# A change to a kernel

A Trainium2 kernel in raw Bass. Each change is traced through the code before it is run; then its result is given, and at the end why.

## The inputs

From the reference program:

~~~python
kernel_name = 'mk_flamingo_gated_d1_seqx_r8_3ce19a'
~~~

The reference program's inputs, by name, type and shape:

~~~text
x: float32 [64, 64, 128]
ctx_1024: float32 [64, 64, 128]
mask_Bx1xS2_if1: int32 [64, 1, 64]
g_xattn: float32 [1]
g_ffn: float32 [1]
L0_xattn_Wq: float32 [128, 128]
L0_xattn_bq: float32 [128]
L0_xattn_Wk: float32 [128, 128]
L0_xattn_bk: float32 [128]
L0_xattn_Wv: float32 [128, 128]
L0_xattn_bv: float32 [128]
L0_xattn_Wo: float32 [128, 128]
L0_xattn_bo: float32 [128]
L0_ffn_W1: float32 [8, 128, 512]
L0_ffn_b1: float32 [8, 512]
L0_ffn_W2: float32 [8, 512, 128]
L0_ffn_b2: float32 [8, 128]
L0_ffn_Wr: float32 [128, 8]
L0_ffn_br: float32 [8]
~~~

## The kernel

This version passes the check below. Parts that the changes do not touch are left out, as marked.

~~~python
import math
from contextlib import ExitStack
import numpy as np
import concourse.bass as bass
from concourse import mybir
F32 = mybir.dt.float32
F16 = mybir.dt.float16
I32 = mybir.dt.int32
ALU = mybir.AluOpType
ACT = mybir.ActivationFunctionType
AX = mybir.AxisListType
PE_ENGINE, SP_ENGINE = mybir.EngineType.PE, mybir.EngineType.SP
P = 128
B, S, D = 64, 64, 128
H, HD = 16, 8
T = B * S // P
NE, FF = 8, 512
FC = FF // P
NS = T + NE - 1
NA = 4
STK = 32
ROW_MASK = 25
MASKED = -60000.0
SCALE = 1.0 / math.sqrt(HD)
EPS = 1e-5
OUT_OF_RANGE = 8192
RING = 4
GOT = 20
W_SCALE = 64.0
QX = D + NE
ROW = 144
R_LOGIT, R_MEAN, R_VAR, R_STD, R_GATE, R_ID = 128, 136, 137, 138, 139, 140
CAP = 33 * P
SORTED = NE * CAP + P
GRP = 4
CHUNKS = ((0, 4), (4, 8), (8, 16), (16, 24), (24, 32))
GROUPS = ((0, 6), (6, 13), (13, 20), (20, 27), (27, 32))
EARLY = 2
SPLIT = GROUPS[EARLY][1]
N1 = math.ceil((SPLIT * P - NE * (P - 1)) / P)
N2 = NS - N1
PACK = 8
W1N, W2N = math.ceil(N1 / PACK), math.ceil(N2 / PACK)
F0 = SPLIT + 14
STEPS = F0 + NS + 3
FRING = 20
C_ID, C_COS, C_SIN, C_IOTA, C_REV, C_POW, C_EPS, C_OCT, NCF = 0, 128, 136, 144, 184, 192, 193, 194, 202
K_ID, K_TRI, K_ONE, K_EXP, K_SEL, K_BASE, NCH = 0, 128, 256, 384, 1408, 2432, 2440
def constants():
    f = np.zeros((P, NCF), np.float32)
    h = np.zeros((P, NCH), np.float16)
    r = np.arange(P)
    f[:, C_ID:C_ID + P] = np.eye(P)
    half = HD // 2
    div = np.exp(np.arange(half, dtype=np.float32) * np.float32(-(math.log(10000.0) / half)))
    ang = (np.arange(S, dtype=np.float32)[:, None] * div[None, :]).astype(np.float32)
    cos, sin = np.cos(ang.astype(np.float64)), np.sin(ang.astype(np.float64))
    c = np.repeat(cos, 2, axis=1)
    s = np.stack([-sin, sin], axis=-1).reshape(S, HD)
    f[:, C_COS:C_COS + HD] = np.tile(c, (P // S, 1))
    f[:, C_SIN:C_SIN + HD] = np.tile(s, (P // S, 1))
    f[:, C_IOTA:C_IOTA + NS] = np.arange(NS)[None, :]
    f[:, C_REV:C_REV + NE] = NE - np.arange(NE)[None, :]
    f[:, C_POW] = -0.5
    f[:, C_EPS] = EPS
    f[:, C_OCT:C_OCT + PACK] = 8.0 ** np.arange(PACK)[None, :]
    h[:, K_ID:K_ID + P] = np.eye(P)
    h[:, K_TRI:K_TRI + P] = r[:, None] < r[None, :]
    h[:, K_ONE:K_ONE + P] = 1
    e = h[:, K_EXP:K_EXP + NE * P].reshape(P, NE, P)
    for i in range(NE):
        e[i, i, :] = 1
        e[32 + i, i, :] = 1
    sel = h[:, K_SEL:K_SEL + 8 * P].reshape(P, 8, P)
    for j in range(8):
        for hh in range(2):
            sel[2 * j + hh, j, S * hh:S * hh + S] = -1
    h[:, K_BASE:K_BASE + NE] = (CAP // P) * np.arange(NE)[None, :]
    ids = (P * np.arange(T)[None, :] + r[:, None]).astype(np.int32)
    return f, h, ids
def wait(eng, sem, n):
    if n > 0:
        eng.wait_ge(sem, n)
def alone(eng, passed):
    eng.sem_inc(passed, 1)
def build(nc, x, ctx_t, mask, g_x, g_f, Wq, bq, Wk, bk, Wv, bv, Wo, bo, W1, W1r, W2, b2, Wr, br,
          x_t, WoN, const_f, const_h, const_i, rows, out):
    stack = ExitStack()
    with stack:
        def sb(name, shape, dt=F32):
            return stack.enter_context(nc.sbuf_tensor(name, shape, dt))
        def sem(name):
            return stack.enter_context(nc.semaphore(name))
        cf = sb("cf", [P, NCF])
        ch = sb("ch", [P, NCH], F16)
        ids = sb("ids", [P, T], I32)
        ident = cf[:, C_ID:C_ID + P]
        cos_t = cf[:, C_COS:C_COS + HD]
        sin_t = cf[:, C_SIN:C_SIN + HD]
        ident_h = ch[:, K_ID:K_ID + P]
        tri_h = ch[:, K_TRI:K_TRI + P]
        ones_h = ch[:, K_ONE:K_ONE + P]
        exp_h = ch[:, K_EXP:K_EXP + NE * P].rearrange("p (e n) -> p e n", e=NE)
        sel_h = ch[:, K_SEL:K_SEL + 8 * P].rearrange("p (j n) -> p j n", j=8)
        base_h = ch[:, K_BASE:K_BASE + NE]
        pick = exp_h[:, 0, :]
        avg = sb("avg", [P, P])
        wq_t = sb("wq_t", [P, D])
        wk_t = sb("wk_t", [P, D])
        wr_n = sb("wr_n", [P, NE])
        wqx = sb("wqx", [P, QX])
        wkv = sb("wkv", [P, 2 * D])
        id_wr = sb("id_wr", [P, QX])
        wo_t = sb("wo_t", [P, D])
        wo_n = sb("wo_n", [P, D])
        wo_x = sb("wo_x", [P, QX])
        bq_bc = sb("bq_bc", [P, D])
        bk_f = sb("bk_f", [P, D])
        bk_h = sb("bk_h", [P, D], F16)
        bv_bc = sb("bv_bc", [P, D])
        bo_col = sb("bo_col", [P, 1])
        c_tmp = sb("c_tmp", [P, D])
        c_col = sb("c_col", [P, 3])
        c_bc = sb("c_bc", [P, D])
        c_h = sb("c_h", [P, QX], F16)
        gates = sb("gates", [P, 2])
        tg = sb("tg", [P, 2])
        warm = sb("warm", [P, 2])
        mask_i = sb("mask_i", [P, T], I32)
        mask_f = sb("mask_f", [P, T])
        mask_s = sb("mask_s", [P, T])
        mask_b = sb("mask_b", [P, T])
        br_bc = sb("br_bc", [P, NE])
        w1_f = sb("w1_f", [P, 2, FF])
        w1_h = sb("w1_h", [P, NE, FF], F16)
        w1_l = sb("w1_l", [P, NE, FF], F16)
        w2_f = sb("w2_f", [P, NE, FC, D])
        w1_r = sb("w1_r", [P, 2, FF])
        b2_f = sb("b2_f", [P, D])
        b2_h = sb("b2_h", [P, D], F16)
        x_all = sb("x_all", [P, T, ROW])
        x_int = x_all[:, :, :].bitcast(I32)
        xt_all = sb("xt_all", [P, T, P])
        ct_all = sb("ct_all", [P, T, P])
        st6 = sb("st6", [P, 2, 6])
        mv = sb("mv", [P, T, 2])
        rvar = sb("rvar", [P, T, 1])
        rstd = sb("rstd", [P, T, 1])
        qk = sb("qk", [P, 2, 2 * D])
        rot = sb("rot", [P, 2, 2 * D])
        rot_s = sb("rot_s", [P, 2, 2 * D])
        WIN = 2 * H * STK + 8
        stk = sb("stk", [P, 2, WIN], F16)
        kT = sb("kT", [P, 2, NA, P], F16)
        qT = sb("qT", [P, RING, NA, P], F16)
        kbd = sb("kbd", [P, RING, 2, 2 * NA, 2, S], F16)
        vx = sb("vx", [P, RING, 2, 8, 32])
        mx = sb("mx", [P, 2, P], F16)
        mxT = sb("mxT", [P, 2, P], F16)
        pr = sb("pr", [P, 2, 8, 2, S])
        rden = sb("rden", [P, 2, H])
        on = sb("on", [P, 2, D])
        onT = sb("onT", [P, 2, P])
        st6b = sb("st6b", [P, 2, 6])
        rvar2 = sb("rvar2", [P, T, 1])
        logit = sb("logit", [P, T, NE])
        lmax = sb("lmax", [P, T])
        ldif = sb("ldif", [P, T, NE])
        lexp = sb("lexp", [P, T, NE])
        lsum = sb("lsum", [P, T])
        gate = sb("gate", [P, T])
        eq = sb("eq", [P, T, NE])
        cand = sb("cand", [P, T, NE])
        cmax = sb("cmax", [P, T])
        oh = sb("oh", [P, T + len(GROUPS) + 1, NE], F16)
        place = sb("place", [P, T, NE])
        dest_i = sb("dest_i", [P, T], I32)
        end_i = sb("end_i", [P, NE], I32)
        end_f = sb("end_f", [P, 2, NE])
        n_f = sb("n_f", [P, NE])
        n_i = sb("n_i", [P, 2, 2, NE], I32)
        full = sb("full", [P, 2, NE])
        base = sb("base", [P, 2, 2, 4 + NE])
        started = sb("started", [P, NE + 1])
        done = sb("done", [P, NE])
        room = sb("room", [P, NE - 1])
        jump = sb("jump", [P, 2, NE - 1])
        te_c = sb("te_c", [1, (W1N + W2N) * PACK, NE - 1])
        te_q = sb("te_q", [1, W1N + W2N, PACK, NE - 1])
        off_c = sb("off_c", [1, NS, NE - 1])
        te_w = sb("te_w", [1, W1N + W2N], I32)
        first = sb("first", [1, NS])
        off_f = sb("off_f", [1, 2, NS])
        off_i = sb("off_i", [1, NS], I32)
        blank = sb("blank", [P, ROW])
        blank_i = blank[:, :].bitcast(I32)
        got = sb("got", [P, GOT, ROW])
        got_i = got[:, :, :].bitcast(I32)
        z = sb("z", [P, 2, D])
        gT = sb("gT", [P, 2, 2, P], F16)
        hT = sb("hT", [P, 2, FC, P])
        fin = sb("fin", [P, FRING, D])
        ps = [stack.enter_context(nc.psum_tensor(f"ps{i}", [P, 1024], F32)) for i in range(4)]
        bank = [ps[i // 2][:, 512 * (i % 2):512 * (i % 2) + 512] for i in range(8)]
        ps_st = ps[0]
        ps_s = ps[1]
        ps_onT = bank[4][:, 0:P]
        ps_op = bank[4][:, P:P + QX]
        ps_rank = bank[4][:, 272:272 + 8 * NE]
        ps_end = bank[4][:, 344:344 + NE]
        ps_stk = bank[5].bitcast(F16)
        ps_mx = bank[5].bitcast(F16)[:, 0:P]
        ps_q = bank[6][:, 0:D]
        ps_lx = bank[6][:, D:QX]
        ps_qx = bank[6][:, 0:QX]
        ps_kv = bank[6][:, 2 * D:4 * D]
        ps_o = bank[7][:, 0:2 * P]
        s_wq, s_wkv, s_wr, s_const, s_cf, s_mk, s_qb, s_kb, s_vo, s_late, s_bld, s_ids = (sem(n) for n in (
            "wq_loaded", "wkv_loaded", "wr_loaded", "const16_loaded", "const32_loaded", "mask_loaded", "query_bias_loaded",
            "key_bias_loaded", "output_weights_loaded", "late_weights_loaded", "expert_biases_loaded", "ids_loaded"))
        s_x = [sem(f"x_loaded{c}") for c in range(len(CHUNKS))]
        s_xt = [sem(f"columns_loaded{c}") for c in range(len(CHUNKS))]
        s_w1ld = [sem(f"w1_loaded{i}") for i in range(2)]
        s_w2ld, s_w1c, s_w1hi, s_w1lo = (sem(n) for n in ("w2_loaded", "w1_last_row_taken_off", "w1_hi_made", "w1_lo_made"))
        (s_avg, s_kz, s_z0, s_z1, s_bq, s_mn, s_mb, s_means, s_wc, s_ks, s_tg, s_prep, s_c, s_cs, s_bh, s_idc,
         s_blank, s_oh0, s_wow) = (sem(n) for n in (
             "averager_made", "kbd_zeroed", "biases_zeroed", "stacks_zeroed", "key_bias_split", "mask_steps", "mask_made",
# ... lines 228 to 231 left out
        s_wox, s_const2, s_idw, s_zb = sem("output_router_made"), sem("selectors_loaded"), sem("identity_copied"), sem("expert_biases_zeroed")
        kbd_ld = [sem(f"kbd_loaded{i}") for i in range(RING)]
        (bn_s, bn_a, rv1, rs1, qkv_done, qe_ev, lx_ev, k_ev, v_ev, rope1, rope2, rope_done, hi_done, lo_done, mrow,
         stk_done, kT_ev, qT_ev, s_done, mx_done, mxT_done, mxT_ev, st_done, p_rdy, pv_done, rden_done,
         on_done, onT_done, onT_ev, op_done, x2_done, bn2_s, bn2_a) = (sem(n) for n in (
             "stats", "mean_var", "var_eps", "rstd_made", "projected", "q_scaled", "router_part_copied", "k_copied", "v_copied",
# ... lines 238 to 259 left out
        def chunk_of(t):
            return next(c for c, (a, b) in enumerate(CHUNKS) if a <= t < b)
        def heads(a, first, n):
            return a[:, first:first + n * STK].rearrange("p (h r) -> p h r", r=STK)
        def q_stack(par):
            return heads(stk[:, par, :], 0, H)
        def k_stack(par):
            return heads(stk[:, par, :], H * STK + 8, H)
        def over_h(a, n):
            return a.rearrange("p (o d) -> p o d", o=1).broadcast_to([P, n, HD])
        def pipeline(step):
            for i in range(STEPS):
                step(i)
        def live(t):
            return 0 <= t < T
        def tile(u):
            return 0 <= u < NS
        def t_bank(u):
            return 6 if u < 4 else 6 + u % 2
        def y_bank(u):
            return 5 if u < 4 else (5, 0)[u % 2]
        def pair(u):
            return (u + N1 % 2) // 2
        def pair_count(u, ring):
            return 16 * sum(1 for v in range(NS) if pair(v) % ring == pair(u) % ring and pair(v) <= pair(u))
        def out_step(u):
            return F0 + 5 + u // 2 if u < 3 else min(max(SCATTER_AT) - 2 + u, STEPS - 1)
        def used(which, u):
            return max((v + 1 for v in range(u) if which(v) == which(u)), default=0)
        def sum_at(g):
            return (GROUPS[g][0] if g < len(GROUPS) else T) + g
        def oh_at(g):
            return slice(sum_at(g) + 1, sum_at(g + 1))
        GROUP_AT = {b - 1 + 6: g for g, (a, b) in enumerate(GROUPS)}
        STATS_AT = {i: (4 + 2 * i, 5 + 2 * i) if i < 4 else (i + 8,) for i in range(T - 8)}
        RSTD_AT = {1: 1, 3: 2, 7: 3, 11: 4, 15: 5, 19: 6, 23: 7}
        SCATTER_AT = {**{i: 1 for i in (*range(15, 21), *range(22, 32))}, 32: 4, 36: 3, 37: 2, 38: 2, 41: 3, 42: 2}
        EXPERT_AT = {4 + 3 * e: e for e in range(NE)}
        block = stack.enter_context(nc.Block())
        @block.sync
        def _(sp):
            sp.dma_start(wq_t[:, :], Wq).then_inc(s_wq, 16)
            sp.dma_start(wr_n[:, :], Wr).then_inc(s_wr, 16)
            a, b = CHUNKS[0]
            sp.dma_start(x_all[:, a:b, 0:D], x_d[:, a:b, :]).then_inc(s_x[0], 16)
            sp.dma_start(wk_t[:, :], Wk).then_inc(s_wkv, 16)
            sp.dma_start(mask_i[:, :], mask).then_inc(s_mk, 16)
# ... lines 307 to 311 left out
            a, b = CHUNKS[1]
            sp.dma_start(x_all[:, a:b, 0:D], x_d[:, a:b, :]).then_inc(s_x[1], 16)
            sp.dma_start(wo_t[:, :], Wo).then_inc(s_vo, 16)
            sp.dma_start(wo_n[:, :], WoN).then_inc(s_vo, 16)
# ... lines 316 to 320 left out
            a, b = CHUNKS[2]
            sp.dma_start(x_all[:, a:b, 0:D], x_d[:, a:b, :]).then_inc(s_x[2], 16)
            def rows_of(c):
                a, b = CHUNKS[c]
                sp.dma_start(x_all[:, a:b, 0:D], x_d[:, a:b, :]).then_inc(s_x[c], 16)
            def columns_of(c):
                a, b = CHUNKS[c]
                sp.dma_start(xt_all[:, a:b, :], xt_d[:, a:b, :]).then_inc(s_xt[c], 16)
            def context_of(c):
                a, b = CHUNKS[c]
                sp.dma_start(ct_all[:, a:b, :], ct_d[:, a:b, :]).then_inc(s_xt[c], 16)
            def step(i):
                t = i - 1
                if live(t):
                    s, par = t % RING, t % 2
                    sp.wait_ge(kT_ev, t + 1)
                    alone(sp, sp_passed)
                    if t < RING:
                        sp.wait_ge(s_kz if t < 2 else s_kz2, 1)
                        alone(sp, sp_passed)
                    wait(sp, st_done, t - RING + 1)
                    alone(sp, sp_passed)
                    for g in range(4):
                        r = slice(STK * g, STK * g + STK)
                        sp.dma_start(kbd[r, s, g // 2, :, g % 2, :],
                                     kT[r, par, :, :].rearrange("p a (b k) -> p (a b) k", b=2)).then_inc(kbd_ld[s], 16)
                if i in (3, 9, 15):
                    columns_of(2 + (i - 3) // 6)
# ... lines 349 to 367 left out
            def row_tile(t, slot, offset):
                wait(sp, f_fin, t - GOT + 1)
                alone(sp, sp_passed)
                if t >= GOT:
                    u = t - GOT
                    sp.wait_ge(f_st[pair(u) % (FRING // 2)], pair_count(u, FRING // 2))
                    alone(sp, sp_passed)
                sp.dma_start(got[:, slot, :], rows[bass.ds(offset, P), :]).then_inc(f_got[pair(t) % (GOT // 2)], 16)
            def offsets(t, b):
                return nc.values_load_multi_w_load_instructions(
                    off_i[0:1, t:min(t + 8, b)], engines=[SP_ENGINE], min_val=0, max_val=SORTED - P,
                    skip_runtime_bounds_check_because="a tile starts in the region of its expert or on the last blank rows")[1]
            def row_tiles(a, b, offs):
                for t in range(a, b):
                    if t > a and (t - a) % 8 == 0:
                        offs = offsets(t, b)
                    row_tile(t, t % GOT, offs[(t - a) % 8])
# ... lines 385 to 407 left out
        def _(pool):
            pool.memset(avg[:, :], 1.0 / P).then_inc(s_avg, 1)
            pool.memset(vx[:, :, :, :, :], 0.0).then_inc(s_vz, 1)
            pool.memset(kbd[:, 0:2, :, :, :, :], 0.0).then_inc(s_kz, 1)
            pool.wait_ge(s_cf, 16)
            def rstd_of(c):
                ts = slice(c * GRP, (c + 1) * GRP)
                pool.wait_ge(rv1, c + 1)
                pool.tensor_tensor(rstd[:, ts, :], rvar[:, ts, :],
                                   cf[:, C_POW:C_POW + 1].rearrange("p (o n) -> p o n", o=1).broadcast_to([P, GRP, 1]),
                                   ALU.pow).then_inc(rs1, 1)
            def rstd2_of(g):
                a, b = GROUPS[g]
                pool.wait_ge(g_var, g + 1)
                pool.tensor_tensor(x_all[:, a:b, R_STD:R_STD + 1], rvar2[:, a:b, :],
                                   cf[:, C_POW:C_POW + 1].rearrange("p (o n) -> p o n", o=1).broadcast_to([P, b - a, 1]),
                                   ALU.pow).then_inc(g_std, 1)
            rstd_of(0)
            sent = [0]
            def scatter():
                t = sent[0]
                g = next(n for n, (a, b) in enumerate(GROUPS) if a <= t < b)
                pool.wait_ge(g_dest, g + 1)
                pool.wait_ge(g_gate, g + 1)
                alone(pool, pool_passed)
                pool.indirect_dma_start(
                    out=rows, out_offset=bass.IndirectOffsetOnAxis(ap=dest_i[:, t:t + 1], axis=0),
                    in_=x_all[:, t, :], in_offset=None,
                    bounds_check=SORTED - 1, oob_is_err=False).then_inc(g_sent[t >= SPLIT], 16)
                sent[0] += 1
            def step(i):
                t = i - 1
                if live(t):
                    par = t % 2
                    pool.wait_ge(hi_done, 2 * t + 2)
# ... lines 443 to 448 left out
                t = i
                if live(t):
                    par = t % 2
                    pool.wait_ge(qe_ev, t + 1)
                    pool.wait_ge(k_ev, t + 1)
                    wait(pool, hi_done, 2 * t - 2)
                    wait(pool, lo_done, t - 1)
                    f = qk[:, par, :].rearrange("p (h d) -> p h d", d=HD)
                    swapped = qk[:, par, :].rearrange("p (c two) -> p c two", two=2)[:, :, ::-1]
                    sin_p = sin_t.rearrange("p (o c two) -> p o c two", o=1, two=2).broadcast_to([P, 2 * H, HD // 2, 2])
                    pool.tensor_tensor(rot[:, par, :].rearrange("p (h d) -> p h d", d=HD), f, over_h(cos_t, 2 * H),
                                       ALU.mult).then_inc(rope1, 1)
                    pool.tensor_tensor(rot_s[:, par, :].rearrange("p (h c two) -> p h c two", c=HD // 2, two=2),
                                       qk[:, par, :].rearrange("p (h c two) -> p h c two", c=HD // 2, two=2)[:, :, :, ::-1],
                                       sin_p, ALU.mult).then_inc(rope2, 1)
                    pool.wait_ge(rope2, t + 1)
                    pool.tensor_tensor(rot[:, par, :], rot[:, par, :], rot_s[:, par, :], ALU.add).then_inc(rope_done, 1)
                if i in RSTD_AT:
                    rstd_of(RSTD_AT[i])
                if i in GROUP_AT:
                    rstd2_of(GROUP_AT[i])
                if i == 4:
                    pool.memset(blank[:, :], 0.0).then_inc(s_blank, 1)
                    pool.wait_ge(s_blank, 1)
                    pool.memset(blank_i[:, R_ID:R_ID + 1], OUT_OF_RANGE).then_inc(s_blank, 1)
                    pool.memset(x_all[:, :, R_ID:ROW], 0.0).then_inc(s_idc, 1)
                for u in range(NS):
                    if out_step(u) != i:
                        continue
                    pool.wait_ge(f_fin, u + 1)
                    alone(pool, pool_passed)
                    pool.indirect_dma_start(
                        out=out_d, out_offset=bass.IndirectOffsetOnAxis(ap=got_i[:, u % GOT, R_ID:R_ID + 1], axis=0),
                        in_=fin[:, u % FRING, :], in_offset=None,
                        bounds_check=B * S - 1, oob_is_err=False).then_inc(f_st[pair(u) % (FRING // 2)], 16)
            pipeline(step)
            for s in range(FRING // 2):
                pool.wait_ge(f_st[s], 16 * sum(1 for u in range(NS) if pair(u) % (FRING // 2) == s))
        @block.scalar
        def _(act):
            a, b = CHUNKS[0]
            act.dma_start(xt_all[:, a:b, :], xt_d[:, a:b, :]).then_inc(s_xt[0], 16)
            act.dma_start(ct_all[:, a:b, :], ct_d[:, a:b, :]).then_inc(s_xt[0], 16)
            act.dma_start(wkv[:, D:2 * D], Wv).then_inc(s_wkv, 16)
            act.dma_start(cf[:, :], const_f).then_inc(s_cf, 16)
            act.dma_start(ch[:, 0:K_EXP + P], const_h[:, 0:K_EXP + P]).then_inc(s_const, 16)
            a, b = CHUNKS[1]
            act.dma_start(xt_all[:, a:b, :], xt_d[:, a:b, :]).then_inc(s_xt[1], 16)
            act.dma_start(ct_all[:, a:b, :], ct_d[:, a:b, :]).then_inc(s_xt[1], 16)
            act.wait_ge(s_wkv, 32)
            act.activation(wkv[:, 0:D], wk_t[:, :], ACT.Copy, scale=W_SCALE).then_inc(s_ks, 1)
            def step(i):
                t = i - 4
                if live(t):
                    act.wait_ge(st_done, t + 1)
                    wait(act, pv_done, t - 1)
                    act.activation(pr[:, t % 2, :, :, :].rearrange("p j b q -> p (j b q)"), ps_st[:, :], ACT.Exp,
                                   scale=SCALE).then_inc(p_rdy, 1)
                t = i - 3
                if live(t):
                    act.wait_ge(mxT_done, t + 1)
                    wait(act, st_done, t - 1)
                    act.activation(mxT[:, t % 2, :], ps_mx, ACT.Copy).then_inc(mxT_ev, 1)
                u = i - F0
                if tile(u):
                    act.wait_ge(f_T, u + 1)
                    wait(act, f_h, u - 1)
                    act.activation(gT[:, u % 2, 0, :], bank[t_bank(u)][:, 0:P], ACT.Copy).then_inc(f_hi, 1)
                t = i
                if live(t):
                    par, s = t % 2, t % RING
                    act.wait_ge(qe_ev, t + 1)
                    act.activation(x_all[:, t, R_LOGIT:R_LOGIT + NE], ps_lx, ACT.Copy).then_inc(lx_ev, 1)
                    if t == 0:
                        act.wait_ge(s_mb, 2)
                    wait(act, rope2, t - 1)
                    act.activation(qk[:, par, D:2 * D], ps_kv[:, 0:D], ACT.Identity, scale=mask_s[:, t:t + 1]).then_inc(k_ev, 1)
                    if t == 0:
                        act.wait_ge(s_z1, 5)
                    wait(act, stk_done, t - 1)
                    act.activation(k_stack(par)[:, :, ROW_MASK], mask_b[:, t:t + 1].broadcast_to([P, H]), ACT.Copy
                                   ).then_inc(mrow, 1)
                if i == 3:
                    act.wait_ge(s_late, 48)
                    act.activation(tg[:, :], gates[:, :], ACT.Tanh).then_inc(s_tg, 1)
                t = i - 1
                if live(t):
                    act.wait_ge(stk_done, t + 1)
                    if t >= 2:
                        act.wait_ge(kbd_ld[(t - 2) % RING], ((t - 2) // RING + 1) * 64)
                    act.activation(kT[:, t % 2, :, :].rearrange("p a n -> p (a n)"), ps_stk[:, NA * P:2 * NA * P], ACT.Copy
                                   ).then_inc(kT_ev, 1)
                    wait(act, st_done, t - RING + 1)
                    act.activation(qT[:, t % RING, :, :].rearrange("p a n -> p (a n)"), ps_stk[:, 0:NA * P], ACT.Copy
                                   ).then_inc(qT_ev, 1)
                t = i
                if live(t):
                    s = t % RING
                    wait(act, pv_done, t - RING + 1)
                    if t == 0:
                        act.wait_ge(s_v1, 2)
                    v_ps = ps_kv[:, D:2 * D].rearrange("p (j hh d) -> p j hh d", hh=2, d=HD)
                    for b in range(2):
                        for hh in range(2):
                            act.activation(vx[64 * hh:64 * hh + 64, s, b, :, 16 * hh:16 * hh + HD],
                                           v_ps[64 * b:64 * b + 64, :, hh, :], ACT.Copy).then_inc(v_ev, 1)
                t = i - 5
                if live(t):
                    act.wait_ge(onT_done, t + 1)
                    wait(act, op_done, t - 1)
                    act.activation(onT[:, t % 2, :], ps_onT, ACT.Copy).then_inc(onT_ev, 1)
                if i - 2 in EXPERT_AT:
                    e = EXPERT_AT[i - 2]
                    act.wait_ge(s_w1c, e + 1)
                    act.activation(w1_h[:, e, :], w1_f[:, e % 2, :], ACT.Copy, scale=W_SCALE).then_inc(s_w1hi, 1)
                if i - 2 in GROUP_AT:
                    g = GROUP_AT[i - 2]
                    a, b = GROUPS[g]
                    act.wait_ge(g_dif, g + 1)
                    act.activation(lexp[:, a:b, :], ldif[:, a:b, :], ACT.Exp).then_inc(g_exp, 1)
                u = i - F0 - 1
                if tile(u):
                    act.wait_ge(f_h, u + 1)
                    wait(act, f_y, u - 1)
                    act.activation(hT[:, u % 2, :, :].rearrange("p c n -> p (c n)"), bank[2 + u % 2], ACT.Gelu,
                                   scale=1.0 / W_SCALE).then_inc(f_gelu, 1)
            pipeline(step)
        @block.tensor
        def _(pe):
            pe.wait_ge(s_wq, 16)
            pe.wait_ge(s_wr, 16)
            pe.wait_ge(s_avg, 1)
            pe.matmul(bank[0][:, 0:D], avg[:, :], wq_t[:, :], start=True, stop=True)
            pe.matmul(bank[0][:, D:QX], avg[:, :], wr_n[:, :], start=True, stop=True).then_inc(s_means, 1)
            def rank_of(g):
                a, b = GROUPS[g]
                n = b - a
                pe.wait_ge(g_oh, g + 1)
                pe.wait_ge(g_sum, g + 1)
                wait(pe, g_read, g)
                o = ps_rank[:, 0:n * NE].rearrange("p (t e) -> p t e", e=NE)
                pe.matmul(o, tri_h, oh[:, oh_at(g), :], start=True, stop=False)
                for m in range(n - 1):
                    k = n - 1 - m
                    pe.matmul(o[:, m + 1:n, :], ones_h,
                              oh[:, sum_at(g) + 1 + m:sum_at(g) + 2 + m, :].broadcast_to([P, k, NE]), start=False, stop=False)
                mm = pe.matmul(o, ones_h, oh[:, sum_at(g):sum_at(g) + 1, :].broadcast_to([P, n, NE]), start=False, stop=True)
                if g in (EARLY, len(GROUPS) - 1):
                    mm = pe.matmul(ps_end, ones_h, oh[:, sum_at(g + 1), :], start=True, stop=True)
                mm.then_inc(g_rank, 1)
            experts, words = {}, {}
            def expert_numbers(u):
                if u in (0, N1):
                    a, b = (0, W1N) if u < N1 else (W1N, W1N + W2N)
                    pe.wait_ge(g_te, 1 if u < N1 else 2)
                    words.update(enumerate(nc.values_load_multi_w_load_instructions(
                        te_w[0:1, a:b], engines=[PE_ENGINE], min_val=0, max_val=8 ** PACK - 1,
                        skip_runtime_bounds_check_because="eight digits of 0 to 7, each a sum of seven comparisons")[1]))
                v = u if u < N1 else u - N1
                experts[u] = pe.snap((words[v // PACK] >> (3 * (v % PACK))) & 7)
            def rows_transposed(u):
                if u == 0:
                    pe.wait_ge(s_w1lo, NE)
                    pe.wait_ge(s_w2ld, 16 * NE)
                    pe.wait_ge(s_bh, 3)
                    pe.wait_ge(v_ev, 4 * T)
                if u == 5:
                    pe.wait_ge(on_done, T)
                pe.wait_ge(f_z, u + 1)
                if u < 6:
                    wait(pe, f_lo, used(t_bank, u))
                pe.transpose(bank[t_bank(u)][:, 0:P], z[:, u % 2, :], ident).then_inc(f_T, 1)
            def first_layer(u):
                e, par = experts[u], u % 2
                if u == 0:
                    pe.wait_ge(mx_done, T)
                pe.wait_ge(f_lo, u + 1)
                for c in range(FC):
                    o = bank[2 + par][:, P * c:P * c + P]
                    w_h = w1_h[:, bass.ds(e, 1), P * c:P * c + P].rearrange("p o n -> p (o n)")
                    w_l = w1_l[:, bass.ds(e, 1), P * c:P * c + P].rearrange("p o n -> p (o n)")
                    pe.matmul(o, w_h, gT[:, par, 0, :], start=True, stop=False)
                    pe.matmul(o, w_h, gT[:, par, 1, :], start=False, stop=False)
                    mm = pe.matmul(o, w_l, gT[:, par, 0, :], start=False, stop=True)
                mm.then_inc(f_h, 1)
            def second_layer(u):
                e, par = experts.pop(u), u % 2
                if u == 0:
                    pe.wait_ge(mxT_ev, T)
                if u == 5:
                    pe.wait_ge(p_rdy, T)
                pe.wait_ge(f_gelu, u + 1)
                if u < 6 or u == NS - 1:
                    wait(pe, f_fin, used(y_bank, u))
                o = bank[y_bank(u)][:, 0:D]
                one = exp_h[:, bass.ds(e, 1), :].rearrange("p o n -> p (o n)")
                pe.matmul(o, one, b2_h[:, :], start=True, stop=False)
                for c in range(FC):
                    mm = pe.matmul(o, hT[:, par, c, :], w2_f[:, bass.ds(e, 1), c, :].rearrange("p o n -> p (o n)"),
                                   start=False, stop=(c == FC - 1))
                mm.then_inc(f_y, 1)
            def step(i):
                t = i
                if live(t):
                    par = t % 2
                    if t == 0:
                        pe.wait_ge(s_wc, 3)
                        pe.wait_ge(s_ks, 1)
                        pe.wait_ge(s_bq, 2)
                        pe.wait_ge(s_const, 16)
                    c = chunk_of(t)
                    if t == CHUNKS[c][0]:
                        pe.wait_ge(s_xt[c], 32)
                    wait(pe, v_ev, 4 * t)
                    wait(pe, lx_ev, t)
                    pe.matmul(ps_qx, xt_all[:, t, :], wqx[:, :], start=True, stop=True)
                    pe.matmul(ps_kv, ct_all[:, t, :], wkv[:, :], start=True, stop=False)
                    pe.matmul(ps_kv[:, 0:D], pick, bk_h[:, :], start=False, stop=True).then_inc(qkv_done, 1)
                t = i - 1
                if live(t):
                    par = t % 2
                    pe.wait_ge(hi_done, 2 * t + 2)
                    pe.wait_ge(lo_done, t + 1)
                    pe.wait_ge(mrow, t + 1)
                    wait(pe, mxT_ev, t - 1)
                    wait(pe, qT_ev, t)
                    for w in range(2):
                        first = w * (H * STK + 8)
                        for a in range(NA):
                            c = (w * NA + a) * P
                            mm = pe.transpose(ps_stk[:, c:c + P], stk[:, par, first + a * P:first + a * P + P], ident_h)
                    mm.then_inc(stk_done, 1)
                t = i - 4
                if live(t):
                    s, par = t % RING, t % 2
                    pe.wait_ge(p_rdy, t + 1)
                    pe.wait_ge(v_ev, t * 4 + 4)
                    wait(pe, on_done, t)
                    for j in range(8):
                        for b in range(2):
                            mm = pe.matmul(ps_o[S * b:S * b + S, 32 * j:32 * j + 32], pr[:, par, j, b, :], vx[:, s, b, j, :],
                                           start=True, stop=True)
                    mm.then_inc(pv_done, 1)
                if tile(i - F0):
                    rows_transposed(i - F0)
                if tile(i - F0 - 1):
                    first_layer(i - F0 - 1)
                t = i - 2
                if live(t):
                    s = t % RING
                    pe.wait_ge(kbd_ld[s], (t // RING) * 64 + 64)
                    pe.wait_ge(qT_ev, t + 1)
                    wait(pe, mx_done, t)
                    for a in range(NA):
                        for b in range(2):
                            mm = pe.matmul(ps_s[S * b:S * b + S, 2 * P * a:2 * P * a + 2 * P], qT[:, s, a, S * b:S * b + S],
                                           kbd[:, s, :, 2 * a + b, :, :].rearrange("p w h k -> p w (h k)"),
                                           start=True, stop=True)
                    mm.then_inc(s_done, 1)
                t = i - 5
                if live(t):
                    if t == 0:
                        pe.wait_ge(s_cs, 2)
                    pe.wait_ge(on_done, t + 1)
                    wait(pe, x2_done, t)
                    if i - 3 in GROUP_AT:
                        pe.wait_ge(g_read, GROUP_AT[i - 3] + 1)
                    pe.transpose(ps_onT, on[:, t % 2, :], ident).then_inc(onT_done, 1)
                if i == 3:
                    pe.wait_ge(s_vo, 64)
                    pe.matmul(bank[4][:, 0:NE], wo_n[:, :], id_wr[:, P:QX], start=True, stop=True).then_inc(s_wox, 1)
                t = i - 3
                if live(t):
                    s, par = t % RING, t % 2
                    if t == 0:
                        pe.wait_ge(s_const2, 16)
                    pe.wait_ge(mxT_ev, t + 1)
                    wait(pe, p_rdy, t)
                    for j in range(8):
                        pe.matmul(ps_st[:, P * j:P * j + P], sel_h[:, j, :], mxT[:, par, :], start=True, stop=False)
                        for b in range(2):
                            c = P * j + S * b
                            mm = pe.matmul(ps_st[:, c:c + S],
                                           kbd[:, s, j % 2, 2 * (j // 2) + b, :, :].rearrange("p h k -> p (h k)"),
                                           qT[:, s, j // 2, S * b:S * b + S], start=False, stop=(b == 1))
                    mm.then_inc(st_done, 1)
                if i - 2 in GROUP_AT:
                    if live(i - 5):
                        pe.wait_ge(onT_ev, i - 4)
                    else:
                        pe.wait_ge(x2_done, T)
                    rank_of(GROUP_AT[i - 2])
                t = i - 5
                if live(t):
                    pe.wait_ge(onT_ev, t + 1)
                    pe.matmul(ps_op, pick, c_h[:, :], start=True, stop=False)
                    pe.matmul(ps_op, onT[:, t % 2, :], wo_x[:, :], start=False, stop=True).then_inc(op_done, 1)
                if tile(i - F0):
                    expert_numbers(i - F0)
                if tile(i - F0 - 2):
                    second_layer(i - F0 - 2)
                t = i - 2
                if live(t):
                    pe.wait_ge(mx_done, t + 1)
                    pe.wait_ge(qT_ev, min(T, t + 2))
                    wait(pe, mxT_ev, t)
                    pe.transpose(ps_mx, mx[:, t % 2, :], ident_h).then_inc(mxT_done, 1)
                if i == 4:
                    pe.wait_ge(s_prep, 5)
                    pe.wait_ge(s_wow, 2)
                    pe.wait_ge(s_idw, 1)
                    pe.matmul(bank[4][:, P:P + QX], c_bc[:, :], id_wr[:, :], start=True, stop=True).then_inc(s_c, 1)
            pipeline(step)
        @block.vector
        def _(dve):
            dve.memset(bk_f[:, :], 0.0).then_inc(s_z0, 1)
            dve.memset(bk_h[:, :], 0.0).then_inc(s_z1, 1)
            dve.memset(stk[:, :, :], 0.0).then_inc(s_z1, 1)
            dve.wait_ge(s_z1, 2)
            for par in range(2):
                dve.memset(q_stack(par)[:, :, ROW_MASK:ROW_MASK + 1], 1.0).then_inc(s_z1, 1)
            dve.memset(mx[:, :, :], 0.0).then_inc(s_z1, 1)
            dve.memset(kbd[:, 2:RING, :, :, :, :], 0.0).then_inc(s_kz2, 1)
            dve.wait_ge(s_z1, 5)
            def stats_of(t):
                if t == CHUNKS[chunk_of(t)][0]:
                    dve.wait_ge(s_x[chunk_of(t)], 16)
                dve.bn_stats(st6[:, t % 2, :], x_all[:, t, 0:D]).then_inc(bn_s, 1)
                dve.wait_ge(bn_s, t + 1)
                dve.bn_aggr(mv[:, t, :], st6[:, t % 2, :]).then_inc(bn_a, 1)
                if t % GRP == GRP - 1:
                    dve.wait_ge(bn_a, t + 1)
                    ts = slice(t + 1 - GRP, t + 1)
                    dve.tensor_scalar(rvar[:, ts, :], mv[:, ts, 1:2], EPS, None, ALU.add).then_inc(rv1, 1)
# ... lines 783 to 785 left out
            for hh in range(2):
                dve.memset(vx[64 * hh:64 * hh + 64, :, :, :, 16 * hh + HD:16 * hh + HD + 1], 1.0).then_inc(s_v1, 1)
            dve.wait_ge(s_means, 1)
            dve.tensor_tensor(wqx[:, 0:D], wq_t[:, :], bank[0][:, 0:D], ALU.subtract).then_inc(s_wc, 1)
# ... lines 790 to 821 left out
            def output_bias_halves():
                dve.wait_ge(s_c, 1)
                dve.wait_ge(s_cz, 1)
                dve.tensor_copy(c_h[up, :], bank[4][up, P:P + QX]).then_inc(s_cs, 1)
                dve.wait_ge(s_cs, 1)
                dve.tensor_tensor(c_h[low, :], bank[4][low, P:P + QX], c_h[low, :], ALU.subtract).then_inc(s_cs, 1)
            def expert_biases():
                dve.wait_ge(s_bld, 32)
                dve.tensor_copy(b2_h[:, :], b2_f[:, :]).then_inc(s_bh, 1)
                dve.wait_ge(s_bh, 1)
                lo = slice(32, 32 + NE)
                dve.tensor_tensor(b2_h[lo, :], b2_f[lo, :], b2_h[lo, :], ALU.subtract).then_inc(s_bh, 1)
                dve.memset(z[:, :, D - 1:D], 1.0).then_inc(s_bh, 1)
            steps = [0]
            def then(ins):
                steps[0] += 1
                ins.then_inc(g_step, 1)
                dve.wait_ge(g_step, steps[0])
            def over_e(a, n):
                return a.rearrange("p (t o) -> p t o", o=1).broadcast_to([P, n, NE])
            def over_t(a, n):
                return a.rearrange("p (o e) -> p o e", o=1).broadcast_to([P, n, NE])
            def group(g):
                a, b = GROUPS[g]
                return slice(a, b), b - a
            def route_var(g):
                ts, n = group(g)
                dve.wait_ge(bn2_a, GROUPS[g][1])
                dve.tensor_scalar(rvar2[:, ts, :], x_all[:, ts, R_VAR:R_VAR + 1], EPS, None, ALU.add).then_inc(g_var, 1)
            def route_scaled(g):
                ts, n = group(g)
                dve.wait_ge(g_std, g + 1)
                dve.tensor_tensor(logit[:, ts, :], x_all[:, ts, R_LOGIT:R_LOGIT + NE],
                                  x_all[:, ts, R_STD:R_STD + 1].broadcast_to([P, n, NE]), ALU.mult).then_inc(r_logit, 1)
            def route_logits(g):
                ts, n = group(g)
                if g == 0:
                    dve.wait_ge(s_late, 48)
                    dve.wait_ge(s_cf, 16)
                dve.wait_ge(r_logit, 3 * g + 1)
                dve.tensor_tensor(logit[:, ts, :], logit[:, ts, :], over_t(br_bc[:, :], n), ALU.add).then_inc(r_logit, 1)
            def route_max(g):
                ts, n = group(g)
                dve.wait_ge(r_logit, 3 * g + 2)
                dve.tensor_reduce(lmax[:, ts], logit[:, ts, :], AX.X, ALU.max).then_inc(r_logit, 1)
            def route_dif(g):
                ts, n = group(g)
                dve.wait_ge(r_logit, 3 * g + 3)
                dve.tensor_tensor(ldif[:, ts, :], logit[:, ts, :], over_e(lmax[:, ts], n), ALU.subtract).then_inc(g_dif, 1)
            def route_cand(g):
                ts, n = group(g)
                dve.wait_ge(g_dif, g + 1)
                dve.scalar_tensor_tensor(out=cand[:, ts, :], in0=ldif[:, ts, :], scalar=0.0,
                                         in1=over_t(cf[:, C_REV:C_REV + NE], n), op0=ALU.is_ge, op1=ALU.mult
                                         ).then_inc(r_first, 1)
            def route_first(g):
                ts, n = group(g)
                dve.wait_ge(r_first, 2 * g + 1)
                dve.tensor_reduce(cmax[:, ts], cand[:, ts, :], AX.X, ALU.max).then_inc(r_first, 1)
            def route_onehot(g):
                ts, n = group(g)
                dve.wait_ge(r_first, 2 * g + 2)
                dve.tensor_tensor(oh[:, oh_at(g), :], cand[:, ts, :], over_e(cmax[:, ts], n), ALU.is_equal).then_inc(g_oh, 1)
            def route_count(g):
                dve.wait_ge(g_oh, g + 1)
                wait(dve, g_sum, g)
                with nc.allow_low_precision(reason="whole numbers up to 33 * 8 + 32"):
                    dve.tensor_reduce(oh[:, sum_at(g + 1), :], oh[:, sum_at(g):sum_at(g + 1), :].rearrange("p t e -> p e t"),
                                      AX.X, ALU.add).then_inc(g_sum, 1)
            def route_place(g):
                ts, n = group(g)
                dve.wait_ge(g_rank, g + 1)
                if g in (EARLY, len(GROUPS) - 1):
                    k = int(g > EARLY)
                    dve.tensor_copy(end_f[:, k, :], ps_end).then_inc(g_end, 1)
                    if k == 1:
                        dve.tensor_copy(end_i[:, :], ps_end).then_inc(g_endi, 1)
                dve.tensor_tensor(place[:, ts, :], ps_rank[:, 0:n * NE].rearrange("p (t e) -> p t e", e=NE),
                                  oh[:, oh_at(g), :], ALU.mult).then_inc(g_read, 1)
            def route_dest(g):
                ts, n = group(g)
                dve.wait_ge(g_read, g + 1)
                with nc.allow_low_precision(reason="a row number, one whole number and seven zeros"):
                    dve.tensor_reduce(dest_i[:, ts], place[:, ts, :], AX.X, ALU.add).then_inc(g_dest, 1)
            def route_sum(g):
                ts, n = group(g)
                dve.wait_ge(g_exp, g + 1)
                dve.tensor_reduce(lsum[:, ts], lexp[:, ts, :], AX.X, ALU.add).then_inc(r_dest, 1)
            def route_recip(g):
                ts, n = group(g)
                dve.wait_ge(r_dest, 2 * g + 1)
                dve.reciprocal(gate[:, ts], lsum[:, ts]).then_inc(r_dest, 1)
            def route_gates(g):
                ts, n = group(g)
                dve.wait_ge(r_dest, 2 * g + 2)
                dve.tensor_scalar(x_all[:, ts, R_GATE], gate[:, ts], tg[:, 1:2], None, ALU.mult).then_inc(g_gate, 1)
            def prefix_sums(k):
                for n in range(3):
                    d = 1 << n
                    p, q = base[:, k, n % 2, :], base[:, k, 1 - n % 2, :]
                    then(dve.tensor_tensor(q[:, 4:4 + NE], p[:, 4:4 + NE], p[:, 4 - d:4 - d + NE], ALU.add))
# ... lines 923 to 937 left out
            def og(a, n):
                return a.rearrange("p (o n) -> p o n", o=1).broadcast_to([1, n, NE - 1])
# ... lines 940 to 963 left out
            def tiles_begun():
                then(dve.tensor_scalar(started[:, 0:NE], base[:, 0, 1, 4:4 + NE], float(N1), None, ALU.min))
                then(dve.tensor_tensor(done[:, :], started[:, 1:NE + 1], started[:, 0:NE], ALU.subtract))
                dve.tensor_scalar(room[:, :], done[:, 1:NE], float(P), float(CAP), ALU.mult, ALU.add)
                then(dve.tensor_scalar(first[:, N1:NS], cf[0:1, C_IOTA:C_IOTA + N2], done[0:1, 0:1], float(P), ALU.add, ALU.mult))
            def step(i):
# ... lines 970 to 983 left out
                t = i - 5
                if live(t):
                    dve.wait_ge(pv_done, t + 1)
                    wait(dve, on_done, t - 1)
                    o_ps = ps_o.rearrange("p (h c) -> p h c", c=16)
# ... lines 989 to 994 left out
                t = i
                if live(t):
                    if t == 0:
                        dve.wait_ge(s_qb, 16)
                    dve.wait_ge(rs1, t // GRP + 1)
                    dve.wait_ge(qkv_done, t + 1)
                    wait(dve, rope2, t - 1)
                    dve.scalar_tensor_tensor(out=qk[:, t % 2, 0:D], in0=ps_q, scalar=rstd[:, t, :], in1=bq_bc[:, :],
                                             op0=ALU.mult, op1=ALU.add).then_inc(qe_ev, 1)
                if i - 2 in EXPERT_AT:
                    e = EXPERT_AT[i - 2]
# ... lines 1006 to 1012 left out
                t = i - 6
                if live(t):
                    dve.wait_ge(op_done, t + 1)
                    dve.wait_ge(lx_ev, t + 1)
                    dve.tensor_tensor(x_all[:, t, 0:QX], ps_op, x_all[:, t, 0:QX], ALU.add).then_inc(x2_done, 1)
                if third is not None:
                    route_place(third)
                t = i - 6
                if live(t):
                    dve.wait_ge(x2_done, t + 1)
                    dve.bn_stats(st6b[:, t % 2, :], x_all[:, t, 0:D]).then_inc(bn2_s, 1)
                    dve.wait_ge(bn2_s, t + 1)
                    dve.bn_aggr(x_all[:, t, R_MEAN:R_MEAN + 2], st6b[:, t % 2, :]).then_inc(bn2_a, 1)
                if i in GROUP_AT:
                    route_var(GROUP_AT[i])
# ... lines 1028 to 1052 left out
                t = i - 2
                if live(t):
                    dve.wait_ge(s_done, t + 1)
                    wait(dve, mxT_done, t - 1)
                    dve.tensor_reduce(mx[:, t % 2, 0:H], ps_s[:, :].rearrange("p (h k) -> p h k", k=S), AX.X, ALU.max
                                      ).then_inc(mx_done, 1)
                t = i
                if live(t):
                    par = t % 2
                    dve.wait_ge(rope_done, t + 1)
# ... lines 1063 to 1109 left out
_INS = ['x', 'ctx_1024', 'mask_Bx1xS2_if1', 'g_xattn', 'g_ffn', 'L0_xattn_Wq', 'L0_xattn_bq', 'L0_xattn_Wk',
        'L0_xattn_bk', 'L0_xattn_Wv', 'L0_xattn_bv', 'L0_xattn_Wo', 'L0_xattn_bo', 'W1_rows', 'W1_last_row',
        'L0_ffn_W2', 'L0_ffn_b2', 'L0_ffn_Wr', 'L0_ffn_br']
def kernel(**inputs):
# ... lines 1114 to 1127 left out
    for name in _INS + ["x_t", "WoN"] + list(tables):
        a = np.ascontiguousarray(laid[name] if name in laid else inputs[name])
        arrays[f"in_{name}"] = a
        args.append(nc.dram_tensor(f"in_{name}", a.shape, mybir.dt.from_np(a.dtype), kind="ExternalInput").ap())
    rows = nc.dram_tensor("rows", (SORTED, ROW), F32, kind="Internal").ap()
    out = nc.dram_tensor("out_0", (B, S, D), F32, kind="ExternalOutput").ap()
# ... lines 1134 to 1137 left out
~~~

## The check

Each version is built for the chip and then run in the instruction-level simulator with its race detector on. The run must end, and the outputs must be finite and agree with the reference within bounds. A version can fail by a data race, a semaphore race, a deadlock, NaN or inf, wrong values, a read of memory that it has not written, or a refusal by the build. The simulator fills memory that was never written with NaN and refuses most reads of bytes that still belong to an earlier tile. The race detector takes semaphore waits and drains, with what follows from them, as order. Queue order serves between TensorE's matmuls and transposes, except in the row-tile case below; on another engine it does not order a compute instruction's write after an earlier compute instruction's read, whatever the distance. It also counts as data races, when nothing orders them, two engines on one PSUM bank and 32-partition quadrant, reads included; two matmuls from different row tiles of one tiling mode into one bank and quadrant; and two Pool instructions in which different Q7 cores both read or both write the same 16 partitions, the cores being counted from each operand's start partition. A wait on an engine's compute instruction covers its earlier compute instructions. Most reads of SBUF or PSUM bytes last written under another tensor's name are refused, padding included.

## Change 1, to the kernel above

~~~diff
--- before.py
+++ after.py
@@ -25,6 +25,7 @@
 EPS = 1e-5
 OUT_OF_RANGE = 8192
 RING = 4
+VRING = 5
 GOT = 20
 W_SCALE = 64.0
 QX = D + NE
@@ -154,7 +155,7 @@
         kT = sb("kT", [P, 2, NA, P], F16)
         qT = sb("qT", [P, RING, NA, P], F16)
         kbd = sb("kbd", [P, RING, 2, 2 * NA, 2, S], F16)
-        vx = sb("vx", [P, RING, 2, 8, 32])
+        vx = sb("vx", [P, VRING, 2, 8, 32])
         mx = sb("mx", [P, 2, P], F16)
         mxT = sb("mxT", [P, 2, P], F16)
         pr = sb("pr", [P, 2, 8, 2, S])
@@ -517,12 +518,13 @@
                 t = i
                 if live(t):
                     par, s = t % 2, t % RING
-                    act.wait_ge(qe_ev, t + 1)
-                    act.activation(x_all[:, t, R_LOGIT:R_LOGIT + NE], ps_lx, ACT.Copy).then_inc(lx_ev, 1)
+                    act.wait_ge(qkv_done, t + 1)
                     if t == 0:
                         act.wait_ge(s_mb, 2)
                     wait(act, rope2, t - 1)
                     act.activation(qk[:, par, D:2 * D], ps_kv[:, 0:D], ACT.Identity, scale=mask_s[:, t:t + 1]).then_inc(k_ev, 1)
+                    act.wait_ge(qe_ev, t + 1)
+                    act.activation(x_all[:, t, R_LOGIT:R_LOGIT + NE], ps_lx, ACT.Copy).then_inc(lx_ev, 1)
                     if t == 0:
                         act.wait_ge(s_z1, 5)
                     wait(act, stk_done, t - 1)
@@ -543,8 +545,8 @@
                                    ).then_inc(qT_ev, 1)
                 t = i
                 if live(t):
-                    s = t % RING
-                    wait(act, pv_done, t - RING + 1)
+                    s = t % VRING
+                    wait(act, pv_done, t - VRING + 1)
                     if t == 0:
                         act.wait_ge(s_v1, 2)
                     v_ps = ps_kv[:, D:2 * D].rearrange("p (j hh d) -> p j hh d", hh=2, d=HD)
@@ -678,9 +680,21 @@
                             c = (w * NA + a) * P
                             mm = pe.transpose(ps_stk[:, c:c + P], stk[:, par, first + a * P:first + a * P + P], ident_h)
                     mm.then_inc(stk_done, 1)
+                t = i - 2
+                if live(t):
+                    s = t % RING
+                    pe.wait_ge(kbd_ld[s], (t // RING) * 64 + 64)
+                    pe.wait_ge(qT_ev, t + 1)
+                    wait(pe, mx_done, t)
+                    for a in range(NA):
+                        for b in range(2):
+                            mm = pe.matmul(ps_s[S * b:S * b + S, 2 * P * a:2 * P * a + 2 * P], qT[:, s, a, S * b:S * b + S],
+                                           kbd[:, s, :, 2 * a + b, :, :].rearrange("p w h k -> p w (h k)"),
+                                           start=True, stop=True)
+                    mm.then_inc(s_done, 1)
                 t = i - 4
                 if live(t):
-                    s, par = t % RING, t % 2
+                    s, par = t % VRING, t % 2
                     pe.wait_ge(p_rdy, t + 1)
                     pe.wait_ge(v_ev, t * 4 + 4)
                     wait(pe, on_done, t)
@@ -693,18 +707,6 @@
                     rows_transposed(i - F0)
                 if tile(i - F0 - 1):
                     first_layer(i - F0 - 1)
-                t = i - 2
-                if live(t):
-                    s = t % RING
-                    pe.wait_ge(kbd_ld[s], (t // RING) * 64 + 64)
-                    pe.wait_ge(qT_ev, t + 1)
-                    wait(pe, mx_done, t)
-                    for a in range(NA):
-                        for b in range(2):
-                            mm = pe.matmul(ps_s[S * b:S * b + S, 2 * P * a:2 * P * a + 2 * P], qT[:, s, a, S * b:S * b + S],
-                                           kbd[:, s, :, 2 * a + b, :, :].rearrange("p w h k -> p w (h k)"),
-                                           start=True, stop=True)
-                    mm.then_inc(s_done, 1)
                 t = i - 5
                 if live(t):
                     if t == 0:
~~~

### Trace

1. Hunks in order.
- `VRING = 5` is a new constant.
- `vx` grows from 4 slots to 5, which is 2 KiB per partition more.
- On the scalar queue at `t = i`, the k copy from `ps_kv` now follows `qkv_done`. The wait on `qe_ev` and the `ps_lx` copy come after it. This touches bank 6, `qk`, `x_all`, `k_ev` and `lx_ev`.
- The v copies use slot `t % VRING` and wait on `pv_done` with `t - VRING + 1`.
- On the tensor queue the score block (`s_done`, `ps_s`, `kbd`, `qT`) moves ahead of the pv block, whose slot becomes `t % VRING`.

2. Slots of `vx`. Tile 0 uses slot 0, tile 4 slot 4, tile 5 slot 0, tile 31 slot 1. The tile 5 write waits for `pv_done` >= 1, so pv of tile 0 has read slot 0. Tile 31 waits for 27, and slot 1 was last read by tile 26, the 27th increment. Tiles 0 to 4 need no wait. On the pv side `t % VRING` names the same slots.

3. Who fills slot 4? `pool.memset(vx[:, :, :, :, :], 0.0)` covers all slots, and the ones memset takes `vx[64 * hh:64 * hh + 64, :, ...]`, again all slots. `act.wait_ge(s_v1, 2)` at t = 0 stands before every v copy. Whether the memsets are ordered between themselves depends on lines 783 to 785, which are left out. The slot count does not alter that order. The growth is small.

4. The moved score block: can it deadlock? At i = 2 it needs `kbd_ld[0]` >= 64, fed by the sync queue after `kT_ev` 1, which the scalar queue gives at its step 1 after `stk_done` 1 from tensor step 1. At i = 10, t = 8: `kbd_ld[0]` >= 192 needs the sync queue past `wait(sp, st_done, 5)`, and that is tile 4's scores, tensor step 7. `qT_ev` >= 9 comes from scalar step 9. `mx_done` >= 8 is vector step 9, from `s_done` 8 at tensor step 9. None needs the pv block of step 10. At i = 33, the last trip, t = 31 has the same distances.

5. Does the moved block meet `first_layer` in banks 2 and 3? `F0` is 34, so `first_layer` starts at step 35, while the scores end at step 33. It also waits `mx_done` >= T. The waits `kbd_ld`, `qT_ev` and `mx_done` moved along with the block, so nothing was dropped there.

6. The scalar queue's reordered reads. Bank 6 holds `ps_q` (columns 0 to 127), `ps_lx` (128 to 135) and `ps_kv` (256 to 511): one bank, all 128 partitions. The vector queue at `t = i` runs `scalar_tensor_tensor(... in0=ps_q ...).then_inc(qe_ev, 1)` after `rs1`, `qkv_done` >= t + 1 and `rope2` >= t - 1. The scalar queue now runs `act.activation(qk[:, par, D:2 * D], ps_kv[:, 0:D], ...)` after `qkv_done` >= t + 1 and `rope2` >= t - 1. Is either read ordered after the other?

7. Middle trip, t = 10. Both engines wait `qkv_done` >= 11 and `rope2` >= 9. `rope2` 9 belongs to tile 8, so it implies `qe_ev` 9 and `k_ev` 9 only. `act.wait_ge(qe_ev, t + 1)` comes after the k copy and so covers only the `ps_lx` and v reads. Earlier waits in scalar step 10 (`st_done` 7, `mxT_done` 8) concern older tiles, and nothing printed for them leads to `qe_ev` 11. In the other direction, the vector's printed waits before `ps_q` are `pv_done` 6, `on_done`, `rs1`, `qkv_done` and `rope2`; none leads to `k_ev` 11. Lines 970 to 983 and 989 to 994 are left out and are not guessed at.

8. First trip: at t = 0 the scalar queue additionally waits `s_mb` >= 2, which concerns the mask and may delay it, but its producer is partly unseen. Last trip, t = 31: `qkv_done` 32 releases both readers, as at t = 10. The Trainium skill's PSUM page states that ScalarE and VectorE reading one bank and quadrant at once collide, even in disjoint columns. The two reads share four quadrants of bank 6 with no printed order between them.

9. Other effects. The write of `qk[:, par, D:2 * D]` is guarded by `rope2` of tile t - 2, and its half differs from the vector's. Tensor's next overwrite of bank 6 waits `v_ev` and `lx_ev`; the v copies queue behind the wait on `qe_ev`, so all the readers are covered. Semaphore counts are unchanged.

10. Weighing: the `vx` ring and the moved score block close. The early k copy removed the only printed wait that separated the two readers of bank 6, on nearly every tile. The forecast is a data race in PSUM, reported between the scalar k copy and the vector query read.

Verdict before the run: it fails with a data race (chance of passing: 4 in 100).

### Result

The version failed with a data race.

~~~text
PsumBankConflict: PSUM bank conflict (core 0): Activation READ(ps3) and the earlier DVE READ(ps3) both use PSUM bank 6, partitions 0-31, and nothing orders them: the earlier instruction is DVE instruction #28 and engine Activation is only synchronized with DVE instructions through #27.
Prior Instruction I-8680 : DVE TensorScalarPtr wait:S[projected]>=1 out=[dt.float32@qk_set:[[512, 128], [1, 128]]] in=[dt.float32@ps3_set:[[1024, 128], [1, 128]], dt.float32@rstd_set:[[32, 128], [1, 1]], dt.float32@bq_bc_set:[[128, 128], [1, 128]]] op0=AluOpType.mult reverse0=False op1=AluOpType.add reverse1=False apply_transpose=False is_tensor_scalar_addr=False is_scalar_tensor_tensor=True is_tensor_tensor_scan=False negate_second_output=False  update:S[q_scaled]++1
Current Instruction I-1619 : ACT Activation wait:S[mask_made]>=2 out=[dt.float32@qk_set+128:[[512, 128], [1, 128]]] in=[dt.float32@ps3_set+256:[[1024, 128], [1, 128]], 0, dt.float32@mask_s_set:[[32, 128], [1, 1]], 0] func=ActivationFunctionType.Identity  update:S[k_copied]++1
~~~

## Trying a fix

Steps 6 and 7 found it: at tile 0, I-1619, the k copy, and I-8680, DVE #28 reading ps_q, share bank 6, with Activation ordered only through #27. The k copy must wait for qe_ev, which follows qkv_done; the new copy order can stay.

~~~diff
--- before.py
+++ after.py
@@ -519,5 +519,5 @@
                 if live(t):
                     par, s = t % 2, t % RING
-                    act.wait_ge(qkv_done, t + 1)
+                    act.wait_ge(qe_ev, t + 1)
                     if t == 0:
                         act.wait_ge(s_mb, 2)
~~~

qe_ev >= t + 1 comes from the ps_q read itself, so every scalar read of bank 6 now follows it; the later equal wait is redundant. The query read needs no k copy of its own tile, so no cycle appears. The remaining risk is a fault hidden so far in the five-slot vx ring, in the score block ahead of pv, or in left-out lines around mask_made. The printed waits for these close, so a pass is likely. Chance of passing: 91 in 100.

The patched version passed the check.

The run confirms that no reported fault remains in the simulator, with the five `vx` slots and the moved score block kept; the patched version was not run on a chip. The patch cures the fault with an order that the two readers need. It gives up the overlap of the k copy with the query read of the same tile, and keeps only the k copy's place ahead of the `ps_lx` copy. The later wait on `qe_ev` is now redundant. The try said that the printed waits close all the remaining risks. They close the use and reuse of the `vx` slots and the moved score block, but they cannot close what rests on left-out lines, such as the order of the `vx` memsets and the producer of `mask_made`; for these only the passing run speaks.

## Why change 1 failed

The deciding rule is in the check and in the Trainium skill's PSUM page: two engines may not access one bank and quadrant at once, reads against reads included, even in disjoint columns, and the check reports such a pair when nothing orders it. Before the change, `act.wait_ge(qe_ev, t + 1)` stood ahead of all the scalar reads of bank 6. That page measured such ScalarE and VectorE reads on trn2: error 1004 and mostly wrong data. A chip is therefore exposed whenever these reads overlap.

The trace in hindsight. Steps 6 and 7 decided it, and they hold: both readers wait for `qkv_done`, and `rope2` reaches only older tiles. Recounted: `rope2` >= 9 at t = 10 stands for tile 8; `kbd_ld[0]` >= 192 at t = 8; slot 1 for tiles 26 and 31; `F0` 34. The first run settles step 8's doubt about tile 0: the scalar queue's wait for `s_mb` >= 2 does not order the k copy after the query read. The patched version keeps the five `vx` slots and the moved score block, so the outcome that steps 2 to 5 expected is confirmed for the check. Steps 3, 7 and 8 touched left-out lines and said so or left the producer open.

To carry over. When an engine's read or write of PSUM is moved ahead of a wait, check whether that wait also kept it apart from another engine's access anywhere in the same bank and quadrant. With no order between them the two can collide, even as reads in disjoint columns.
